# A change to a kernel

A Trainium2 kernel in raw Bass. Each change is traced through the code before it is run; then its result is given, and at the end why.

## The inputs

From the reference program:

~~~python
kernel_name = 'mk_gnn_preln_d1_gnn_r8_a14c38'
_drawn_inputs = setup_inputs
def setup_inputs(seed: int=0):
    np.random.seed(seed)
    _w = jnp.asarray
    def _rec_inputs():
        import jax
        import jax.numpy as jnp
        _gk = jax.random.key(seed)
        x = -0.000202 + 1 * jax.random.normal(jax.random.fold_in(_gk, 1), (6250, 128), jnp.float32)
        _s = jax.random.randint(jax.random.fold_in(_gk, 2), (50000,), 0, 6250, jnp.int32)
        _d = jax.random.randint(jax.random.fold_in(_gk, 3), (50000,), 0, 6250, jnp.int32)
        _loop = jnp.arange(6250, dtype=jnp.int32)
        src = jnp.concatenate([_s, _d, _loop])
        dst = jnp.concatenate([_d, _s, _loop])
        _o = jnp.argsort(dst, stable=True)
        src = src[_o]
        dst = dst[_o]
        edge_attr_128 = -8.16379e-05 + 0.999858 * jax.random.normal(jax.random.fold_in(_gk, 12), (106250, 128), jnp.float32)
        return (x, src, dst, edge_attr_128)
    x, src, dst, edge_attr_128 = _rec_inputs()
    def _L0_gnn_setup():
        import jax, jax.numpy as jnp
        import numpy as np
        N_NODES = 6250
        N_EDGES = 100000
        F_X = 128
        F_E = 128
        HIDDEN = 512
        F_OUT = 128
        key = jax.random.key(seed)
        k1, k2, k3, k4, k5, k6 = jax.random.split(key, 6)
        nodes = jax.random.normal(k1, (N_NODES, F_X), dtype=jnp.float32)
        edge_attr = jax.random.normal(k2, (N_EDGES, F_E), dtype=jnp.float32)
        senders = jax.random.randint(k3, (N_EDGES,), 0, N_NODES, dtype=jnp.int32)
        receivers = jax.random.randint(k4, (N_EDGES,), 0, N_NODES, dtype=jnp.int32)
        W1 = jax.random.normal(k5, (F_E + F_X, HIDDEN), dtype=jnp.float32) * (1.0 / np.sqrt(F_E + F_X))
        b1 = jnp.zeros((HIDDEN,), dtype=jnp.float32)
        W2 = jax.random.normal(k6, (HIDDEN, F_OUT), dtype=jnp.float32) * (1.0 / np.sqrt(HIDDEN))
        b2 = jnp.zeros((F_OUT,), dtype=jnp.float32)
        return {'nodes': nodes, 'edge_attr': edge_attr, 'senders': senders, 'receivers': receivers, 'W1': W1, 'b1': b1, 'W2': W2, 'b2': b2}
    _L0_gnn_all = _L0_gnn_setup()
    _L0_gnn_in = {k: v for k, v in _L0_gnn_all.items() if k in ('W1', 'b1', 'W2', 'b2')}
    del _L0_gnn_all
    return {'x': x, 'src': src, 'dst': dst, 'edge_attr_128': edge_attr_128, 'L0_gnn_W1': _L0_gnn_in['W1'], 'L0_gnn_b1': _L0_gnn_in['b1'], 'L0_gnn_W2': _L0_gnn_in['W2'], 'L0_gnn_b2': _L0_gnn_in['b2']}
def setup_inputs(seed=0):
    import zlib
    import numpy as np
    out = dict(_drawn_inputs(seed))
    spreads = {'L0_gnn_b1': (0.0, 0.1), 'L0_gnn_b2': (0.0, 0.1)}
    factors = {}
    for name, (base, spread) in spreads.items():
        noise = np.random.default_rng([zlib.crc32(name.encode()), seed]).standard_normal(out[name].shape)
        drawn = base * np.exp(spread * noise) if base else spread * noise
        out[name] = jnp.asarray(drawn.astype(out[name].dtype))
    for name, factor in factors.items():
        out[name] = (out[name] * factor).astype(out[name].dtype)
    return out
~~~

## The kernel

This version passes the check below. Parts that the changes do not touch are left out, as marked.

~~~python
from contextlib import ExitStack
import concourse.bass as bass
from concourse import mybir
P = 128
F32 = mybir.dt.float32
F32R = mybir.dt.float32r
I32 = mybir.dt.int32
ALU = mybir.AluOpType
ACT = mybir.ActivationFunctionType
AX_X = mybir.AxisListType.X
G = 3
CHUNK = P * G
W = 32
TILES = 4
ROUND = TILES * CHUNK
RING = 8
HOTS = 8
BLOCK = 2 * P
SLACK = 3 * CHUNK
WIDE = 512
CLEARS = 8
def graph_layer(nc, x, dst, edge_attr, W1, b1, W2, b2, out):
    N, F = x.shape
    E = edge_attr.shape[0]
    H = W1.shape[1]
    HT = H // P
    MEAN = E // N
    FULL = E // CHUNK
    REST = E - FULL * CHUNK
    GR = 7
    KREST = REST // GR
    NR = FULL // TILES
    NROUNDS = NR + 1
    NB = -(-N // BLOCK)
    NLAST = N - (NB - 1) * BLOCK
    NWIDE = -(-(N + W) // WIDE)
    CC = FULL - 2 * P
# ... lines 38 to 40 left out
    def rounds_by(b):
        if b >= NB - 1:
            return NROUNDS
        need = MEAN * BLOCK * (b + 1) + SLACK
        return min(-(-need // ROUND), NR)
    for b in range(NB - 1):
        assert ROUND * rounds_by(b) - SLACK >= MEAN * BLOCK * (b + 1) or rounds_by(b) == NROUNDS
    ROUNDS = [list(range(rounds_by(b - 1) if b else 0, rounds_by(b))) for b in range(NB)]
    assert max(len(r) for r in ROUNDS) <= 4
    def chunks_of(r):
        return [FULL] if r == NR else list(range(r * TILES, (r + 1) * TILES))
    def chunks_by(b):
        return min(rounds_by(b) * TILES, FULL) + (rounds_by(b) == NROUNDS)
    def width(b):
        return NLAST // 2 if isinstance(b, int) and b == NB - 1 else P
    ONES = 3
    NS = (NB + ONES) // 2
    assert (NB - ONES) % 2 == 0
    def blocks_of(s):
        if isinstance(s, int) and s < ONES:
            return [s]
        return [s * 2 - ONES, s * 2 - ONES + 1]
    def start_of(s):
        return s * BLOCK if isinstance(s, int) and s < ONES else s * (2 * BLOCK) - ONES * BLOCK
    def group_of(b):
        return b if b < ONES else (b + ONES) // 2
    def group1(k):
        b = k - 1
        return group_of(b) if b >= 0 and blocks_of(group_of(b))[-1] == b else None
    def group2(k):
        return group1(k - 1)
    EARLY = ONES
    FLAG = 19
    assert group1(FLAG) is not None and group2(FLAG) is None
    def cols_of(s):
        return sum(2 * width(b) for b in blocks_of(s))
    def place(b):
        first = BLOCK if b >= ONES and (b - ONES) % 2 else 0
        return slice(first, first + 2 * width(b))
    with ExitStack() as ctx:
        def sb(name, shape, dt=F32):
            return ctx.enter_context(nc.sbuf_tensor(name, shape, dt))
        def sem(name):
            return ctx.enter_context(nc.semaphore(name))
# ... lines 85 to 88 left out
        xs = sb("xs", [P, NB, 2 * F])
        onehot = sb("onehot", [P, HOTS, TILES * G, W])
        relA = sb("relA", [P, CHUNK])
        relB = sb("relB", [P, CHUNK])
# ... lines 93 to 97 left out
        colB = sb("colB", [P, 8])
# ... lines 99 to 105 left out
        ident = sb("ident", [P, P])
        sums = sb("sums", [P, 2, 4 * F])
        w1 = sb("w1", [P, 2, H])
        w1_hi = sb("w1_hi", [P, 2, H], F32R)
        w1_lo = sb("w1_lo", [P, 2, H], F32R)
# ... lines 111 to 124 left out
        hidden = sb("hidden", [P, HT, 2 * BLOCK])
        outrow = sb("outrow", [P, 2, 2 * F])
        early = hidden[:, :, :].rearrange("p t n -> p (t n)").bitcast(I32)
        dstA = early[:, 0:CHUNK]
        dstB = early[:, CHUNK:2 * CHUNK]
# ... lines 130 to 136 left out
        bank = [ctx.enter_context(nc.psum_tensor(f"bank{i}", [P, 512], F32)) for i in range(8)]
        sums_ps = bank[0]
        turn_ps = bank[1]
        tr_ps = bank[2]
        hid_ps = [bank[3], bank[4], bank[6], bank[7]]
        out_ps = bank[5]
        row_ps = bank[5]
        last_ps = turn_ps
        misc_ps = bank[7]
        dst_landed = [sem(f"dst_landed{i}") for i in range(4)]
        x_first_landed = sem("x_first_landed")
        x_next_landed = sem("x_next_landed")
        x_landed = [sem(f"x_landed{i}") for i in range(4)]
        x_last_landed = sem("x_last_landed")
        b1_landed = sem("b1_landed")
        b2_landed = sem("b2_landed")
        w1_landed = sem("w1_landed")
        w2_landed = sem("w2_landed")
        edges_landed = [sem(f"edges_landed{i}") for i in range(RING)]
        const_step = sem("const_step")
        ident_ready = sem("ident_ready")
        limit_ready = sem("limit_ready")
        iota_i_ready = sem("iota_i_ready")
        iota_ready = sem("iota_ready")
        agg_cleared = sem("agg_cleared")
        rel_ready = sem("rel_ready")
        rel_turned = sem("rel_turned")
        rel_copied = sem("rel_copied")
        bases_turned = sem("bases_turned")
        bases_ready = sem("bases_ready")
# ... lines 167 to 182 left out
        w1_hi_ready = sem("w1_hi_ready")
        w1_ready = sem("w1_ready")
# ... lines 185 to 189 left out
        hidden_summed = sem("hidden_summed")
        hidden_ready = sem("hidden_ready")
# ... lines 192 to 210 left out
        x_v = x[0:(NB - 1) * BLOCK, :].rearrange("(b p j) f -> p b (j f)", p=P, j=2)
# ... lines 212 to 216 left out
        def _(sp):
            def load(r):
                if r >= RING:
                    sp.wait_ge(round_summed, r - RING + 1)
                slot = r % RING
                if r == NR:
                    sp.dma_start(edges[0:KREST, slot, 0:GR * F], rest_v).then_inc(edges_landed[slot], 16)
                else:
                    sp.dma_start(edges[:, slot, :].rearrange("p (t n) -> p t n", t=TILES),
                                 rounds_v[:, r, :, :]).then_inc(edges_landed[slot], 16)
            def load_x(b):
                if b - 3 >= 4:
                    sp.wait_ge(x_landed[b % 4], 16 * ((b - 3) // 4))
                sp.dma_start(xs[:, b, :], x_v[:, b, :]).then_inc(x_landed[b % 4], 16)
            def store(n, s):
                sp.wait_ge(out_added, n + 1)
                bs = blocks_of(s)
                if isinstance(s, int) and s == NS - 1:
                    sp.dma_start(out_v[:, bs[0], :], outrow[:, 0, :]).then_inc(stored, 16)
                    sp.wait_ge(last_added, 1 if n < NS else 2)
                    sp.dma_start(out_last_v, outrow[0:width(NB - 1), 1, :]).then_inc(stored, 16)
                elif len(bs) == 1:
                    sp.dma_start(out_v[:, s, :], outrow[:, s % 2, :]).then_inc(stored_one[s % 2] if n < NS else stored, 16)
                else:
                    sp.dma_start(out_v[:, bass.ds(bs[0], 2), :], outrow[:, :, :]).then_inc(stored, 16)
            sp.dma_start(dstA[:, :], dst[0:P * CHUNK].rearrange("(c e) -> c e", e=CHUNK)).then_inc(dst_landed[0], 16)
            load(0)
            load(1)
            sp.dma_start(w1[:, :, :], W1.rearrange("(t p) h -> p t h", p=P)).then_inc(w1_landed, 16)
            load(2)
            sp.dma_start(xs[:, 1:3, :], x_v[:, 1:3, :]).then_inc(x_next_landed, 16)
            load(3)
            load(4)
            sp.dma_start(w2[:, :, :], W2.rearrange("(t p) f -> p t f", p=P)).then_inc(w2_landed, 16)
            for r in range(5, RING):
                load(r)
            for k in range(NB):
                if 3 <= k + 3 < NB - 1:
                    load_x(k + 3)
                if k + 3 == NB - 1:
                    sp.dma_start(xs[0:NLAST // 2, NB - 1, :], x_last_v).then_inc(x_last_landed, 16)
                early = k <= EARLY + 1
                if early and group2(k - 1) is not None:
# ... lines 260 to 265 left out
            store(NS - 2, NS - 2)
            sp.wait_ge(flag_ready, 1)
            again = sp.value_load(flag[0:1, 0:1], min_val=0, max_val=1)
            store(NS - 1, NS - 1)
            sp.wait_ge(stored, 16 * (NS - ONES + 1))
            with sp.If(again > 0):
                with sp.Fori(0, FULL) as c:
                    sp.wait_ge(wide_summed, c * NWIDE + 1)
                    sp.dma_start(edges[:, 0:1, 0:G * F], chunks_v[:, bass.ds(c, 1), :]).then_inc(wide_landed, 16)
                sp.wait_ge(wide_summed, FULL * NWIDE + 1)
                sp.dma_start(edges[0:KREST, 0, 0:GR * F], rest_v).then_inc(wide_landed, 16)
# ... lines 277 to 283 left out
        def _(pool):
            def spread(b):
                w, par = width(b), b % 2
                pool.wait_ge(stats_ready, b + 1)
                if b >= 2:
                    pool.wait_ge(xn_ready, b - 1)
                nc.gpsimd.tensor_scalar(var[0:w, par, :], meanvar[0:w, par, :, 1], 1e-5, None,
                                        ALU.add).then_inc(var_ready, 1)
                nc.gpsimd.tensor_scalar(negmean[0:w, par, :], meanvar[0:w, par, :, 0], -1.0, None,
                                        ALU.mult).then_inc(var_ready, 1)
                pool.wait_ge(var_ready, 2 * b + 2)
                nc.gpsimd.tensor_tensor(rstd[0:w, par, :], var[0:w, par, :], power[0:w, :], ALU.pow).then_inc(pow_ready, 1)
                pool.wait_ge(pow_ready, b + 1)
                nc.gpsimd.tensor_tensor(shift[0:w, par, :], negmean[0:w, par, :], rstd[0:w, par, :],
                                        ALU.mult).then_inc(rstd_ready, 1)
            nc.gpsimd.memset(ident[:, :], 0.0).then_inc(const_step, 1)
            nc.gpsimd.iota(iota_i[:, 0:WIDE], [[1, WIDE]], base=0, channel_multiplier=0).then_inc(iota_i_ready, 1)
            for i in range(3):
                nc.gpsimd.iota(limit_i[:, i:i + 1], [[0, 1]], base=i * P * CHUNK - SLACK,
                               channel_multiplier=CHUNK).then_inc(const_step, 1)
            nc.gpsimd.memset(power[:, :], -0.5).then_inc(const_step, 1)
            pool.wait_ge(const_step, 5)
            nc.gpsimd.affine_select(out=ident[:, :], in_=ident[:, :], compare_op=ALU.not_equal, fill=1.0,
                                    base=0, pattern=[[-1, P]], channel_multiplier=1).then_inc(ident_ready, 1)
            nc.gpsimd.tensor_copy(limit[:, :], limit_i[:, :]).then_inc(limit_ready, 1)
            n = NWIDE * WIDE // CLEARS
            def clear(first, last):
                for i in range(first, last):
                    nc.gpsimd.memset(aggT[:, i * n:(i + 1) * n], 0.0).then_inc(agg_cleared, 1)
            clear(0, 1)
            pool.wait_ge(rel_ready, 1)
            clear(1, 6)
            pool.wait_ge(rel_ready, 4)
            spread(0)
            clear(6, CLEARS)
            for b in range(1, NB):
                spread(b)
        @block.scalar
        def _(act):
            act.dma_start(xs[:, 0, :], x_v[:, 0, :]).then_inc(x_first_landed, 16)
            act.dma_start(dstB[:, :], dst[P * CHUNK:2 * P * CHUNK].rearrange("(c e) -> c e", e=CHUNK)
                          ).then_inc(dst_landed[1], 16)
            act.dma_start(dstC[:, :], dst[2 * P * CHUNK:FULL * CHUNK].rearrange("(c e) -> c e", e=CHUNK)
                          ).then_inc(dst_landed[2], 16)
            act.dma_start(dstD[:, :], dst[FULL * CHUNK:E].rearrange("(a e) -> a e", a=1)).then_inc(dst_landed[3], 16)
            act.dma_start(b1_row[:, :], b1.rearrange("(t p) -> t p", p=P)).then_inc(b1_landed, 16)
            act.dma_start(b2_all[:, :], b2.partition_broadcast(P)).then_inc(b2_landed, 16)
            def normalise(b):
                w, par = width(b), b % 2
                act.wait_ge(rstd_ready, b + 1)
                if b >= 2:
                    act.wait_ge(h_turned, b - 1)
                for j in range(2):
                    ins = nc.scalar.activation(xn[0:w, par, j, :], xs[0:w, b, j * F:(j + 1) * F], ACT.Relu,
                                               bias=shift[0:w, par, j:j + 1], scale=rstd[0:w, par, j:j + 1])
                ins.then_inc(xn_ready, 1)
            def h_out(b):
                w = width(b)
                act.wait_ge(h_turned, b + 1)
                nc.scalar.activation(hT_hi[:, b * BLOCK:b * BLOCK + 2 * w], tr_ps[:, 0:2 * w],
                                     ACT.Copy).then_inc(hT_hi_ready, 1)
            def copy_sums(k):
                act.wait_ge(round_summed, rounds_by(k))
                if k >= 2:
                    act.wait_ge(sums_turned, k - 1)
                rows, n = (W, F) if k == NB - 1 else (P, len(ROUNDS[k]) * F)
                nc.scalar.activation(sums[0:rows, k % 2, 0:n], sums_ps[0:rows, 0:n], ACT.Copy).then_inc(sums_copied, 1)
            def round_agg(b, added, halves, n):
                act.wait_ge(agg_added, added)
                if not (isinstance(n, int) and n == 0):
                    act.wait_ge(hidden_summed, n * HT)
                nc.scalar.activation(agg_hi[:, halves].rearrange("f (j p) -> f j p", j=2),
                                     aggT[:, bass.ds(b * BLOCK, halves.stop - halves.start)
                                          ].rearrange("f (p j) -> f j p", j=2), ACT.Copy).then_inc(agg_hi_ready, 1)
            def relu(n, s):
                cols = cols_of(s)
                for t in range(HT):
                    act.wait_ge(hidden_summed, n * HT + t + 1)
                    if t == 0 and not (isinstance(n, int) and n == 0):
                        act.wait_ge(out_summed, n)
                    nc.scalar.activation(hidden[:, t, 0:cols], hid_ps[t][:, 0:cols], ACT.Relu,
                                         bias=b1_col[:, t:t + 1]).then_inc(hidden_ready, 1)
            act.wait_ge(iota_i_ready, 1)
            nc.scalar.activation(iota[:, :], iota_i[:, 0:WIDE], ACT.Copy).then_inc(iota_ready, 1)
            act.wait_ge(w1_landed, 16)
            nc.scalar.activation(w1_hi[:, :, :], w1[:, :, :], ACT.Copy).then_inc(w1_hi_ready, 1)
            normalise(0)
            act.wait_ge(rel_turned, 3)
            act.wait_ge(rel_copied, 5)
            nc.scalar.activation(b1_col[:, :], misc_ps[:, 96:96 + HT], ACT.Copy).then_inc(b1_ready, 1)
            h_out(0)
            copy_sums(0)
            act.wait_ge(b1_ready, 1)
            for k in range(1, NB):
                early = k <= EARLY
                if 2 <= k <= EARLY + 1:
                    h_out(k - 1)
                if k >= EARLY + 2:
                    h_out(k)
                if not early:
                    copy_sums(k)
                if k == EARLY + 1:
                    h_out(k)
                round_agg(k - 1, chunks_by(k - 1), place(k - 1), group_of(k - 1))
                if group1(k) is not None:
                    relu(group1(k), group1(k))
                if k == 1:
                    normalise(1)
                if early:
                    copy_sums(k)
                    normalise(k + 1)
                if k == EARLY:
                    normalise(k + 2)
                if not early and k + 2 < NB:
                    normalise(k + 2)
            round_agg(NB - 1, FULL + 1, place(NB - 1), NS - 1)
            relu(NS - 1, NS - 1)
            act.wait_ge(flag_ready, 1)
            again = act.value_load(flag[0:1, 0:1], min_val=0, max_val=1)
            with act.If(again > 0):
                act.wait_ge(wide_added, FULL * NWIDE + NWIDE + 1)
                def again_group(n, s):
                    act.wait_ge(stored, 16 * (n - ONES + 1))
                    for i, b in enumerate(blocks_of(s)):
                        round_agg(b, FULL + 1, slice(i * BLOCK, i * BLOCK + 2 * width(b)), n)
                    relu(n, s)
# ... lines 410 to 415 left out
        def _(dve):
            links = [0]
            def link(ins):
                links[0] += 1
                ins.then_inc(vec_step, 1)
                dve.wait_ge(vec_step, links[0])
            def build(r):
                if r >= HOTS:
                    dve.wait_ge(round_summed, r - HOTS + 1)
                slot = r % HOTS
                if r == NR:
                    hot, of, p = onehot[0:KREST, slot, 0:GR, :], relT_rest[0:KREST, :], KREST
                else:
                    hot, p = onehot[:, slot, :, :], P
                    of = relT[:, r * TILES:(r + 1) * TILES, :].rearrange("p c g -> p (c g)")
                n = of.shape[-1]
                nc.vector.tensor_tensor(hot, of.unsqueeze(2).to_broadcast([p, n, W]),
                                        iota[0:p, 0:W].unsqueeze(1).to_broadcast([p, n, W]),
                                        ALU.is_equal).then_inc(onehot_ready, 1)
            def stats(b):
                w, par = width(b), b % 2
                if b == 0:
                    dve.wait_ge(x_first_landed, 16)
                elif b < 3:
                    dve.wait_ge(x_next_landed, 16)
                elif b == NB - 1:
                    dve.wait_ge(x_last_landed, 16)
                else:
                    dve.wait_ge(x_landed[b % 4], 16 * ((b - 3) // 4 + 1))
                for j in range(2):
                    nc.vector.bn_stats(halves[0:w, par, j, :], xs[0:w, b, j * F:(j + 1) * F]).then_inc(halves_ready, 1)
                if b >= 2:
                    dve.wait_ge(rstd_ready, b - 1)
                dve.wait_ge(halves_ready, 2 * b + 2)
                for j in range(2):
                    ins = nc.vector.bn_aggr(meanvar[0:w, par, j, :], halves[0:w, par, j, :])
                ins.then_inc(stats_ready, 1)
            def add_b2(b):
                w = width(b)
                dve.wait_ge(xn_ready, b + 1)
                if b == 0:
                    dve.wait_ge(b2_landed, 16)
                r = xs[0:w, b, :].rearrange("p (j f) -> p j f", j=2)
                nc.vector.tensor_tensor(r, r, b2_all[0:w, :].unsqueeze(1).to_broadcast([w, 2, F]),
                                        ALU.add).then_inc(residual_ready, 1)
            def rest_of_h(b):
                w = width(b)
                dve.wait_ge(hT_hi_ready, b + 1)
                cols = slice(b * BLOCK, b * BLOCK + 2 * w)
                nc.vector.tensor_tensor(hT_lo[:, cols], tr_ps[:, 0:2 * w], hT_hi[:, cols].bitcast(F32),
                                        ALU.subtract).then_inc(hT_lo_ready, 1)
            def rest_of_agg(n, b, halves):
                dve.wait_ge(agg_hi_ready, n + 1)
                split = lambda t: t.rearrange("f (j p) -> f j p", j=2)
                nc.vector.tensor_tensor(split(agg_lo[:, halves]),
                                        aggT[:, bass.ds(b * BLOCK, halves.stop - halves.start)
                                             ].rearrange("f (p j) -> f j p", j=2),
                                        split(agg_hi[:, halves].bitcast(F32)), ALU.subtract).then_inc(agg_lo_ready, 1)
            def finish(n, s):
# ... lines 475 to 495 left out
                else:
                    ins = nc.vector.tensor_tensor(outrow[:, :, :], out_ps[:, :].rearrange("p (b f) -> p b f", b=2),
                                                  xs[:, bass.ds(bs[0], 2), :], ALU.add)
                ins.then_inc(out_added, 1)
            def load_bases(k):
                first, last = (chunks_by(k - 1) if k else 0), chunks_by(k)
                _, bases = nc.values_load_multi_w_load_instructions(
                    base_tab[0:1, first:last], engines=[dve.engine], min_val=0, max_val=N - 1,
                    skip_runtime_bounds_check_because="clamped when written")
                return bases
            def add_sums(k, bases):
                first, last = (chunks_by(k - 1) if k else 0), chunks_by(k)
                dve.wait_ge(sums_turned, k + 1)
                if k:
                    dve.wait_ge(agg_added, first)
                order = list(range(first, last, 2)) + list(range(first + 1, last, 2))
                for n, c in enumerate(order):
                    if c == first + 1:
                        dve.wait_ge(agg_added, first + n)
                    win = aggT[:, bass.ds(bases[c - first], W)]
                    at = (c - first) * W
                    nc.vector.tensor_tensor(win, turn_ps[:, at:at + W], win, ALU.add).then_inc(agg_added, 1)
            def relative(i, d, col, rel):
                dve.wait_ge(dst_landed[i], 16)
                link(nc.vector.tensor_copy(col[:, 0:1], d[:, 0:1]))
                nc.vector.tensor_scalar(rel[:, :], d[:, :], col[:, 0:1], None, ALU.subtract).then_inc(rel_ready, 1)
            def turned_ab(i, done, first=0, last=P):
                nc.vector.tensor_copy(
                    relT[:, i * P + first:i * P + last, :].rearrange("p c g -> p g c"),
                    hid_ps[i][:, 0:G * P].rearrange("p (g c) -> p g c", c=P)[:, :, first:last]).then_inc(done, 1)
            def turned_cd(done):
                nc.vector.tensor_copy(relT[:, 2 * P:FULL, :].rearrange("p c g -> p g c"),
                                      misc_ps[:, 0:G * CC].rearrange("p (g c) -> p g c", c=CC)).then_inc(done, 1)
                nc.vector.tensor_copy(relT_rest[0:KREST, :], misc_ps[0:KREST, 64:64 + GR]).then_inc(done, 1)
            def overrun_top(col, rel):
                link(nc.vector.tensor_reduce(col[:, 1:2], rel[:, :], AX_X, ALU.max))
            def overrun_low(col, rel):
                link(nc.vector.tensor_reduce(col[:, 2:3], rel[:, :], AX_X, ALU.min))
            def overrun_limit(col, lim):
                if lim is None:
                    link(nc.vector.tensor_scalar(col[:, 3:4], col[:, 0:1], float(-MEAN), float(FULL * CHUNK - SLACK),
                                                 ALU.mult, ALU.add))
                else:
                    link(nc.vector.scalar_tensor_tensor(col[:, 3:4], col[:, 0:1], float(-MEAN), lim, ALU.mult, ALU.add))
                link(nc.vector.scalar_tensor_tensor(col[:, 4:5], col[:, 2:3], -1.0, col[:, 3:4], ALU.mult, ALU.max))
                nc.vector.scalar_tensor_tensor(col[:, 5:6], col[:, 1:2], float(-(W - 1)), col[:, 4:5], ALU.add,
                                               ALU.max).then_inc(overrun_ready, 1)
            relative(0, dstA, colA, relA)
            dve.wait_ge(rel_turned, 1)
            turned_ab(0, rel_copied, 0, 4 * TILES)
            dve.wait_ge(rel_copied, 1)
            dve.wait_ge(iota_ready, 1)
            for r in ROUNDS[0]:
                build(r)
            turned_ab(0, rel_copied, 4 * TILES, P)
            relative(1, dstB, colB, relB)
            relative(2, dstC, colC, relC)
            relative(3, dstD, colD, relD)
            dve.wait_ge(bases_turned, 1)
            nc.vector.tensor_scalar(base_tab[:, 0:P], row_ps[0:1, 0:P], 0.0, float(N - 1), ALU.max,
                                    ALU.min).then_inc(bases_ready, 1)
            stats(0)
            dve.wait_ge(w1_hi_ready, 1)
            nc.vector.tensor_tensor(w1_lo[:, :, :], w1[:, :, :], w1_hi[:, :, :].bitcast(F32),
                                    ALU.subtract).then_inc(w1_ready, 1)
            dve.wait_ge(rel_turned, 2)
            turned_ab(1, rel_copied)
            dve.wait_ge(rel_turned, 3)
            turned_cd(rel_copied)
            dve.wait_ge(bases_turned, 2)
            nc.vector.tensor_scalar(base_tab[:, P:FULL], row_ps[0:1, P:FULL], 0.0, float(N - 1), ALU.max,
                                    ALU.min).then_inc(bases_ready, 1)
            nc.vector.tensor_scalar(base_tab[:, FULL:FULL + 1], colD[:, 0:1], 0.0, float(N - 1), ALU.max,
                                    ALU.min).then_inc(bases_ready, 1)
            rest_of_h(0)
            dve.wait_ge(rel_copied, 5)
            build(ROUNDS[1][0])
            stats(1)
            stats(2)
            dve.wait_ge(bases_ready, 3)
            bases = load_bases(0)
            for k in range(1, NB):
                if 2 <= k <= EARLY + 1:
                    rest_of_h(k - 1)
                if k == 1:
                    dve.wait_ge(agg_cleared, CLEARS)
                add_sums(k - 1, bases)
                if k >= EARLY + 1:
                    rest_of_h(k)
                if k == 1:
                    for r in ROUNDS[1][1:]:
                        build(r)
                rest_of_agg(k - 1, k - 1, place(k - 1))
                if k + 1 < NB:
# ... lines 590 to 641 left out
            with dve.If(again > 0):
# ... lines 643 to 655 left out
                def wide(c, of, p, g):
                    with dve.Fori(0, NWIDE) as j:
                        n = c * NWIDE + j
                        dve.wait_ge(wide_added, n + 1)
                        nc.vector.tensor_scalar(wide_dst[0:p, 0:g], of, wide_base[0:p, bass.ds(j, 1)], None,
                                                ALU.subtract).then_inc(wide_dst_ready, 1)
                        dve.wait_ge(wide_dst_ready, n + 1)
                        dve.wait_ge(wide_summed, n + 1)
# ... lines 664 to 673 left out
                def again_group(n, s):
                    for i, b in enumerate(blocks_of(s)):
                        rest_of_agg(NB + b, b, slice(i * BLOCK, i * BLOCK + 2 * width(b)))
                    finish(n, s)
# ... lines 678 to 680 left out
                    again_group(NS + s, s)
                again_group(2 * NS - 1, NS - 1)
        @block.tensor
        def _(pe):
            def turn_ab(i, rel):
                for g in range(G):
                    ins = nc.tensor.transpose(hid_ps[i][:, g * P:(g + 1) * P], rel[:, g:CHUNK:G], ident[:, :])
                return ins
            def turn_cd():
                for g in range(G):
                    nc.tensor.transpose(misc_ps[:, g * CC:(g + 1) * CC], relC[:, g:CHUNK:G], ident[0:CC, 0:CC])
                for g in range(GR):
                    ins = nc.tensor.transpose(misc_ps[0:KREST, 64 + g:65 + g], relD[0:1, g:REST:GR], ident[0:1, 0:1])
                return ins
            def turn_column_a(i):
                return nc.tensor.transpose(row_ps[0:1, 0:P], colA[:, i:i + 1], ident[:, :])
            def turn_columns_bc(i):
                nc.tensor.transpose(row_ps[0:1, P:2 * P], colB[:, i:i + 1], ident[:, :])
                return nc.tensor.transpose(row_ps[0:1, 2 * P:FULL], colC[:, i:i + 1], ident[0:CC, 0:CC])
            def sum_rounds(k, first=0, last=4):
                if k >= 1 and first == 0:
                    pe.wait_ge(sums_copied, k)
                for i, r in list(enumerate(ROUNDS[k]))[first:last]:
                    slot, hots = r % RING, r % HOTS
                    cols = slice(i * F, (i + 1) * F)
                    pe.wait_ge(edges_landed[slot], 16 * (r // RING + 1))
                    pe.wait_ge(onehot_ready, r + 1)
                    if r == NR:
                        for g in range(GR):
                            ins = nc.tensor.matmul(sums_ps[0:W, cols], onehot[0:KREST, hots, g, :],
                                                   edges[0:KREST, slot, g * F:(g + 1) * F], start=(g == 0),
                                                   stop=(g == GR - 1))
                    else:
                        for g in range(G):
                            for t in range(TILES):
                                e = t * G + g
                                ins = nc.tensor.matmul(sums_ps[t * W:(t + 1) * W, cols], onehot[:, hots, e, :],
                                                       edges[:, slot, e * F:(e + 1) * F], start=(g == 0),
                                                       stop=(g == G - 1))
                    ins.then_inc(round_summed, 1)
            def turn_sums(k):
                pe.wait_ge(sums_copied, k + 1)
                if k >= 1:
                    pe.wait_ge(agg_added, chunks_by(k - 1))
                rows = W if k == NB - 1 else P
                for i in range(len(ROUNDS[k])):
                    ins = nc.tensor.transpose(turn_ps[:, i * F:i * F + rows], sums[0:rows, k % 2, i * F:(i + 1) * F],
                                              ident[0:rows, 0:rows])
                ins.then_inc(sums_turned, 1)
            def turn_x(b):
                w, par = width(b), b % 2
                pe.wait_ge(xn_ready, b + 1)
                if b >= 1:
                    pe.wait_ge(hT_lo_ready, b)
                for j in range(2):
                    ins = nc.tensor.transpose(tr_ps[:, j * w:(j + 1) * w], xn[0:w, par, j, :], ident[0:w, 0:w])
                ins.then_inc(h_turned, 1)
            def layer1_h(n, s):
                cols = cols_of(s)
                here = bass.ds(start_of(s), cols)
                if not (isinstance(n, int) and n == 0):
                    pe.wait_ge(hidden_ready, n * HT)
                if isinstance(n, int) and n < NS:
                    pe.wait_ge(hT_lo_ready, blocks_of(s)[-1] + 1)
                for t in range(HT):
                    to = slice(t * P, (t + 1) * P)
                    products = ((w1_hi, hT_hi), (w1_hi, hT_lo), (w1_lo, hT_hi))
                    for i, (wt, v) in enumerate(products):
                        nc.tensor.matmul(hid_ps[t][:, 0:cols], wt[:, 1, to], v[:, here], start=(i == 0), stop=False)
            def layer1_agg(n, s, done):
                cols = cols_of(s)
                pe.wait_ge(agg_lo_ready, done)
                for t in range(HT):
                    to = slice(t * P, (t + 1) * P)
                    products = ((w1_hi, agg_hi), (w1_hi, agg_lo), (w1_lo, agg_hi))
                    for i, (wt, v) in enumerate(products):
                        ins = nc.tensor.matmul(hid_ps[t][:, 0:cols], wt[:, 0, to], v[:, 0:cols], start=False, stop=(i == 2))
                    ins.then_inc(hidden_summed, 1)
            def layer2(n, s):
                if not (isinstance(n, int) and n == 0):
                    pe.wait_ge(out_added, n)
                ends = isinstance(s, int) and s == NS - 1
                at = 0
                for i, b in enumerate(blocks_of(s)):
                    w = width(b)
                    o = last_ps if ends and i else out_ps[:, 2 * i * F:2 * (i + 1) * F]
                    if ends and i and n >= NS:
                        pe.wait_ge(last_added, 1)
                    for j in range(2):
                        for t in range(HT):
                            if i == 0 and j == 0:
                                pe.wait_ge(hidden_ready, n * HT + t + 1)
                            ins = nc.tensor.matmul(o[0:w, j * F:(j + 1) * F], hidden[:, t, at:at + w], w2[:, t, :],
                                                   start=(t == 0), stop=(t == HT - 1))
                        at += w
                    if ends and i == 0:
                        ins.then_inc(out_summed, 1)
                ins.then_inc(last_summed if ends else out_summed, 1)
            pe.wait_ge(ident_ready, 1)
            pe.wait_ge(rel_ready, 1)
            turn_ab(0, relA).then_inc(rel_turned, 1)
            turn_column_a(0).then_inc(bases_turned, 1)
            sum_rounds(0, 0, 2)
            pe.wait_ge(rel_ready, 2)
            turn_ab(1, relB).then_inc(rel_turned, 1)
            pe.wait_ge(rel_ready, 4)
            pe.wait_ge(b1_landed, 16)
            nc.tensor.transpose(misc_ps[:, 96:96 + HT], b1_row[:, :], ident[0:HT, 0:HT])
            turn_cd().then_inc(rel_turned, 1)
            pe.wait_ge(bases_ready, 1)
            turn_columns_bc(0).then_inc(bases_turned, 1)
            sum_rounds(0, 2, 3)
            turn_x(0)
            sum_rounds(0, 3, 4)
            turn_sums(0)
            for k in range(1, NB):
                one, two = group1(k), group2(k)
                if k == 1:
                    pe.wait_ge(w1_ready, 1)
                    pe.wait_ge(rel_copied, 5)
                    pe.wait_ge(b1_ready, 1)
                if k == 2:
                    pe.wait_ge(w2_landed, 16)
                    pe.wait_ge(bases_ready, 2)
                if k == FLAG + 1:
                    pe.wait_ge(over_read, 1)
                if k <= EARLY:
                    sum_rounds(k, 0, 1)
                    if two is not None:
                        layer2(two, two)
                        sum_rounds(k, 1, 2)
                    layer1_h(one, one)
                    layer1_agg(one, one, blocks_of(one)[-1] + 1)
                    sum_rounds(k, 1 if two is None else 2, 4)
                    turn_x(k)
                    turn_sums(k)
                else:
                    sum_rounds(k)
                    if k == EARLY + 1:
                        turn_x(k)
                    if two is not None:
                        layer2(two, two)
                    if one is not None:
                        layer1_h(one, one)
                    turn_sums(k)
                    if k + 1 < NB:
# ... lines 827 to 839 left out
            with pe.If(again > 0):
# ... lines 841 to 845 left out
                pe.wait_ge(wide_copied, 4)
                nc.tensor.transpose(row_ps[0:1, 0:P], colA[:, 0:1], ident[:, :]).then_inc(wide_summed, 1)
                def wide(c, kp, gs):
                    with pe.Fori(0, NWIDE) as j:
                        n = c * NWIDE + j
                        pe.wait_ge(wide_landed, 16 * (c + 1))
                        pe.wait_ge(wide_hot_ready, n + 1)
                        for g in range(gs):
                            ins = nc.tensor.matmul(sums_ps[:, :], edges[0:kp, 0, g * F:(g + 1) * F],
                                                   wide_hot[0:kp, g * WIDE:(g + 1) * WIDE], start=(g == 0),
                                                   stop=(g == gs - 1))
                        ins.then_inc(wide_summed, 1)
# ... lines 858 to 860 left out
                def again_group(n, s):
                    layer1_h(n, s)
                    layer1_agg(n, s, NB + blocks_of(s)[-1] + 1)
                    layer2(n, s)
# ... lines 865 to 869 left out
_INS = ["x", "dst", "edge_attr_128", "L0_gnn_W1", "L0_gnn_b1", "L0_gnn_W2", "L0_gnn_b2"]
def kernel(**inputs):
# ... lines 872 to 877 left out
    for name in _INS:
        a = _np.ascontiguousarray(inputs[name])
        arrays[f"in_{name}"] = a
        args.append(nc.dram_tensor(f"in_{name}", a.shape, _mybir.dt.from_np(a.dtype), kind="ExternalInput").ap())
    out = nc.dram_tensor("out_rows", inputs["x"].shape, F32, kind="ExternalOutput").ap()
# ... lines 883 to 886 left out
~~~

## The check

Each version is built for the chip and then run in the instruction-level simulator with its race detector on. The run must end, and the outputs must be finite and agree with the reference within bounds. A version can fail by a data race, a semaphore race, a deadlock, NaN or inf, wrong values, a read of memory that it has not written, or a refusal by the build. The simulator fills memory that was never written with NaN and refuses most reads of bytes that still belong to an earlier tile.

## Change 1, to the kernel above

~~~diff
--- before.py
+++ after.py
@@ -74,6 +74,8 @@
     assert group1(FLAG) is not None and group2(FLAG) is None
     def cols_of(s):
         return sum(2 * width(b) for b in blocks_of(s))
+    def alone(s):
+        return isinstance(s, int) and s < ONES
     def place(b):
         first = BLOCK if b >= ONES and (b - ONES) % 2 else 0
         return slice(first, first + 2 * width(b))
@@ -142,7 +144,12 @@
         out_ps = bank[5]
         row_ps = bank[5]
         last_ps = turn_ps
-        misc_ps = bank[7]
+        rel_ps = [hid_ps[0], turn_ps]
+        misc_ps = bank[5][:, 384:512]
+        def hidden_of(s, t):
+            if alone(s):
+                return hid_ps[2 * (s % 2) + t // 2][:, (t % 2) * BLOCK:(t % 2 + 1) * BLOCK]
+            return hid_ps[t][:, 0:cols_of(s)]
         dst_landed = [sem(f"dst_landed{i}") for i in range(4)]
         x_first_landed = sem("x_first_landed")
         x_next_landed = sem("x_next_landed")
@@ -150,7 +157,7 @@
         x_last_landed = sem("x_last_landed")
         b1_landed = sem("b1_landed")
         b2_landed = sem("b2_landed")
-        w1_landed = sem("w1_landed")
+        w1_landed = [sem(f"w1_landed{i}") for i in range(2)]
         w2_landed = sem("w2_landed")
         edges_landed = [sem(f"edges_landed{i}") for i in range(RING)]
         const_step = sem("const_step")
@@ -228,6 +235,8 @@
                 if b - 3 >= 4:
                     sp.wait_ge(x_landed[b % 4], 16 * ((b - 3) // 4))
                 sp.dma_start(xs[:, b, :], x_v[:, b, :]).then_inc(x_landed[b % 4], 16)
+            def load_w1(half):
+                sp.dma_start(w1[:, half, :], W1[half * P:(half + 1) * P, :]).then_inc(w1_landed[half], 16)
             def store(n, s):
                 sp.wait_ge(out_added, n + 1)
                 bs = blocks_of(s)
@@ -241,10 +250,11 @@
                     sp.dma_start(out_v[:, bass.ds(bs[0], 2), :], outrow[:, :, :]).then_inc(stored, 16)
             sp.dma_start(dstA[:, :], dst[0:P * CHUNK].rearrange("(c e) -> c e", e=CHUNK)).then_inc(dst_landed[0], 16)
             load(0)
+            load_w1(1)
+            sp.dma_start(xs[:, 1:3, :], x_v[:, 1:3, :]).then_inc(x_next_landed, 16)
             load(1)
-            sp.dma_start(w1[:, :, :], W1.rearrange("(t p) h -> p t h", p=P)).then_inc(w1_landed, 16)
+            load_w1(0)
             load(2)
-            sp.dma_start(xs[:, 1:3, :], x_v[:, 1:3, :]).then_inc(x_next_landed, 16)
             load(3)
             load(4)
             sp.dma_start(w2[:, :, :], W2.rearrange("(t p) f -> p t f", p=P)).then_inc(w2_landed, 16)
@@ -310,13 +320,12 @@
             def clear(first, last):
                 for i in range(first, last):
                     nc.gpsimd.memset(aggT[:, i * n:(i + 1) * n], 0.0).then_inc(agg_cleared, 1)
-            clear(0, 1)
-            pool.wait_ge(rel_ready, 1)
-            clear(1, 6)
-            pool.wait_ge(rel_ready, 4)
+            clear(0, 2)
             spread(0)
+            clear(2, 6)
+            spread(1)
             clear(6, CLEARS)
-            for b in range(1, NB):
+            for b in range(2, NB):
                 spread(b)
         @block.scalar
         def _(act):
@@ -361,40 +370,37 @@
                     act.wait_ge(hidden_summed, n * HT + t + 1)
                     if t == 0 and not (isinstance(n, int) and n == 0):
                         act.wait_ge(out_summed, n)
-                    nc.scalar.activation(hidden[:, t, 0:cols], hid_ps[t][:, 0:cols], ACT.Relu,
+                    nc.scalar.activation(hidden[:, t, 0:cols], hidden_of(s, t), ACT.Relu,
                                          bias=b1_col[:, t:t + 1]).then_inc(hidden_ready, 1)
+            def round_w1(half):
+                act.wait_ge(w1_landed[half], 16)
+                nc.scalar.activation(w1_hi[:, half, :], w1[:, half, :], ACT.Copy).then_inc(w1_hi_ready, 1)
             act.wait_ge(iota_i_ready, 1)
             nc.scalar.activation(iota[:, :], iota_i[:, 0:WIDE], ACT.Copy).then_inc(iota_ready, 1)
-            act.wait_ge(w1_landed, 16)
-            nc.scalar.activation(w1_hi[:, :, :], w1[:, :, :], ACT.Copy).then_inc(w1_hi_ready, 1)
             normalise(0)
-            act.wait_ge(rel_turned, 3)
+            round_w1(1)
+            h_out(0)
+            round_w1(0)
+            normalise(1)
             act.wait_ge(rel_copied, 5)
+            act.wait_ge(bases_ready, 2)
             nc.scalar.activation(b1_col[:, :], misc_ps[:, 96:96 + HT], ACT.Copy).then_inc(b1_ready, 1)
-            h_out(0)
+            h_out(1)
             copy_sums(0)
+            normalise(2)
             act.wait_ge(b1_ready, 1)
             for k in range(1, NB):
                 early = k <= EARLY
-                if 2 <= k <= EARLY + 1:
-                    h_out(k - 1)
-                if k >= EARLY + 2:
+                if k >= 2:
                     h_out(k)
                 if not early:
                     copy_sums(k)
-                if k == EARLY + 1:
-                    h_out(k)
                 round_agg(k - 1, chunks_by(k - 1), place(k - 1), group_of(k - 1))
                 if group1(k) is not None:
                     relu(group1(k), group1(k))
-                if k == 1:
-                    normalise(1)
                 if early:
                     copy_sums(k)
-                    normalise(k + 1)
-                if k == EARLY:
-                    normalise(k + 2)
-                if not early and k + 2 < NB:
+                if k + 2 < NB:
                     normalise(k + 2)
             round_agg(NB - 1, FULL + 1, place(NB - 1), NS - 1)
             relu(NS - 1, NS - 1)
@@ -522,11 +528,15 @@
             def turned_ab(i, done, first=0, last=P):
                 nc.vector.tensor_copy(
                     relT[:, i * P + first:i * P + last, :].rearrange("p c g -> p g c"),
-                    hid_ps[i][:, 0:G * P].rearrange("p (g c) -> p g c", c=P)[:, :, first:last]).then_inc(done, 1)
+                    rel_ps[i][:, 0:G * P].rearrange("p (g c) -> p g c", c=P)[:, :, first:last]).then_inc(done, 1)
             def turned_cd(done):
                 nc.vector.tensor_copy(relT[:, 2 * P:FULL, :].rearrange("p c g -> p g c"),
                                       misc_ps[:, 0:G * CC].rearrange("p (g c) -> p g c", c=CC)).then_inc(done, 1)
                 nc.vector.tensor_copy(relT_rest[0:KREST, :], misc_ps[0:KREST, 64:64 + GR]).then_inc(done, 1)
+            def rest_of_w1(half):
+                dve.wait_ge(w1_hi_ready, 2 - half)
+                nc.vector.tensor_tensor(w1_lo[:, half, :], w1[:, half, :], w1_hi[:, half, :].bitcast(F32),
+                                        ALU.subtract).then_inc(w1_ready, 1)
             def overrun_top(col, rel):
                 link(nc.vector.tensor_reduce(col[:, 1:2], rel[:, :], AX_X, ALU.max))
             def overrun_low(col, rel):
@@ -541,46 +551,46 @@
                 nc.vector.scalar_tensor_tensor(col[:, 5:6], col[:, 1:2], float(-(W - 1)), col[:, 4:5], ALU.add,
                                                ALU.max).then_inc(overrun_ready, 1)
             relative(0, dstA, colA, relA)
+            stats(0)
             dve.wait_ge(rel_turned, 1)
             turned_ab(0, rel_copied, 0, 4 * TILES)
             dve.wait_ge(rel_copied, 1)
             dve.wait_ge(iota_ready, 1)
-            for r in ROUNDS[0]:
-                build(r)
+            build(0)
+            build(1)
+            relative(1, dstB, colB, relB)
             turned_ab(0, rel_copied, 4 * TILES, P)
-            relative(1, dstB, colB, relB)
             relative(2, dstC, colC, relC)
             relative(3, dstD, colD, relD)
+            rest_of_w1(1)
+            rest_of_h(0)
             dve.wait_ge(bases_turned, 1)
             nc.vector.tensor_scalar(base_tab[:, 0:P], row_ps[0:1, 0:P], 0.0, float(N - 1), ALU.max,
                                     ALU.min).then_inc(bases_ready, 1)
-            stats(0)
-            dve.wait_ge(w1_hi_ready, 1)
-            nc.vector.tensor_tensor(w1_lo[:, :, :], w1[:, :, :], w1_hi[:, :, :].bitcast(F32),
-                                    ALU.subtract).then_inc(w1_ready, 1)
+            for r in ROUNDS[0][2:]:
+                build(r)
+            stats(1)
+            rest_of_w1(0)
             dve.wait_ge(rel_turned, 2)
             turned_ab(1, rel_copied)
             dve.wait_ge(rel_turned, 3)
+            dve.wait_ge(bases_turned, 2)
             turned_cd(rel_copied)
-            dve.wait_ge(bases_turned, 2)
             nc.vector.tensor_scalar(base_tab[:, P:FULL], row_ps[0:1, P:FULL], 0.0, float(N - 1), ALU.max,
                                     ALU.min).then_inc(bases_ready, 1)
             nc.vector.tensor_scalar(base_tab[:, FULL:FULL + 1], colD[:, 0:1], 0.0, float(N - 1), ALU.max,
                                     ALU.min).then_inc(bases_ready, 1)
-            rest_of_h(0)
+            stats(2)
             dve.wait_ge(rel_copied, 5)
             build(ROUNDS[1][0])
-            stats(1)
-            stats(2)
+            rest_of_h(1)
             dve.wait_ge(bases_ready, 3)
             bases = load_bases(0)
             for k in range(1, NB):
-                if 2 <= k <= EARLY + 1:
-                    rest_of_h(k - 1)
                 if k == 1:
                     dve.wait_ge(agg_cleared, CLEARS)
                 add_sums(k - 1, bases)
-                if k >= EARLY + 1:
+                if k >= 2:
                     rest_of_h(k)
                 if k == 1:
                     for r in ROUNDS[1][1:]:
@@ -684,7 +694,7 @@
         def _(pe):
             def turn_ab(i, rel):
                 for g in range(G):
-                    ins = nc.tensor.transpose(hid_ps[i][:, g * P:(g + 1) * P], rel[:, g:CHUNK:G], ident[:, :])
+                    ins = nc.tensor.transpose(rel_ps[i][:, g * P:(g + 1) * P], rel[:, g:CHUNK:G], ident[:, :])
                 return ins
             def turn_cd():
                 for g in range(G):
@@ -736,26 +746,31 @@
                     ins = nc.tensor.transpose(tr_ps[:, j * w:(j + 1) * w], xn[0:w, par, j, :], ident[0:w, 0:w])
                 ins.then_inc(h_turned, 1)
             def layer1_h(n, s):
-                cols = cols_of(s)
-                here = bass.ds(start_of(s), cols)
-                if not (isinstance(n, int) and n == 0):
+                here = bass.ds(start_of(s), cols_of(s))
+                if isinstance(n, int) and n == 2:
+                    pe.wait_ge(hidden_ready, HT)
+                elif not isinstance(n, int) or n > 2:
                     pe.wait_ge(hidden_ready, n * HT)
                 if isinstance(n, int) and n < NS:
                     pe.wait_ge(hT_lo_ready, blocks_of(s)[-1] + 1)
                 for t in range(HT):
                     to = slice(t * P, (t + 1) * P)
+                    opens = t % 2 == 0 or not alone(s)
                     products = ((w1_hi, hT_hi), (w1_hi, hT_lo), (w1_lo, hT_hi))
                     for i, (wt, v) in enumerate(products):
-                        nc.tensor.matmul(hid_ps[t][:, 0:cols], wt[:, 1, to], v[:, here], start=(i == 0), stop=False)
+                        nc.tensor.matmul(hidden_of(s, t), wt[:, 1, to], v[:, here], start=(opens and i == 0), stop=False)
             def layer1_agg(n, s, done):
                 cols = cols_of(s)
                 pe.wait_ge(agg_lo_ready, done)
                 for t in range(HT):
                     to = slice(t * P, (t + 1) * P)
+                    closes = t % 2 == 1 or not alone(s)
                     products = ((w1_hi, agg_hi), (w1_hi, agg_lo), (w1_lo, agg_hi))
                     for i, (wt, v) in enumerate(products):
-                        ins = nc.tensor.matmul(hid_ps[t][:, 0:cols], wt[:, 0, to], v[:, 0:cols], start=False, stop=(i == 2))
-                    ins.then_inc(hidden_summed, 1)
+                        ins = nc.tensor.matmul(hidden_of(s, t), wt[:, 0, to], v[:, 0:cols], start=False,
+                                               stop=(closes and i == 2))
+                    if closes:
+                        ins.then_inc(hidden_summed, 2 if alone(s) else 1)
             def layer2(n, s):
                 if not (isinstance(n, int) and n == 0):
                     pe.wait_ge(out_added, n)
@@ -780,27 +795,34 @@
             pe.wait_ge(rel_ready, 1)
             turn_ab(0, relA).then_inc(rel_turned, 1)
             turn_column_a(0).then_inc(bases_turned, 1)
-            sum_rounds(0, 0, 2)
+            sum_rounds(0, 0, 1)
+            turn_x(0)
             pe.wait_ge(rel_ready, 2)
             turn_ab(1, relB).then_inc(rel_turned, 1)
+            pe.wait_ge(rel_copied, 2)
+            pe.wait_ge(w1_ready, 1)
+            layer1_h(0, 0)
+            sum_rounds(0, 1, 2)
             pe.wait_ge(rel_ready, 4)
             pe.wait_ge(b1_landed, 16)
+            pe.wait_ge(bases_ready, 1)
             nc.tensor.transpose(misc_ps[:, 96:96 + HT], b1_row[:, :], ident[0:HT, 0:HT])
             turn_cd().then_inc(rel_turned, 1)
-            pe.wait_ge(bases_ready, 1)
             turn_columns_bc(0).then_inc(bases_turned, 1)
             sum_rounds(0, 2, 3)
-            turn_x(0)
+            turn_x(1)
+            layer1_h(1, 1)
             sum_rounds(0, 3, 4)
+            pe.wait_ge(rel_copied, 3)
             turn_sums(0)
             for k in range(1, NB):
                 one, two = group1(k), group2(k)
                 if k == 1:
-                    pe.wait_ge(w1_ready, 1)
+                    pe.wait_ge(w1_ready, 2)
+                if k == 2:
+                    pe.wait_ge(w2_landed, 16)
                     pe.wait_ge(rel_copied, 5)
                     pe.wait_ge(b1_ready, 1)
-                if k == 2:
-                    pe.wait_ge(w2_landed, 16)
                     pe.wait_ge(bases_ready, 2)
                 if k == FLAG + 1:
                     pe.wait_ge(over_read, 1)
@@ -809,15 +831,14 @@
                     if two is not None:
                         layer2(two, two)
                         sum_rounds(k, 1, 2)
-                    layer1_h(one, one)
                     layer1_agg(one, one, blocks_of(one)[-1] + 1)
                     sum_rounds(k, 1 if two is None else 2, 4)
-                    turn_x(k)
+                    turn_x(k + 1)
                     turn_sums(k)
+                    if k == 1:
+                        layer1_h(2, 2)
                 else:
                     sum_rounds(k)
-                    if k == EARLY + 1:
-                        turn_x(k)
                     if two is not None:
                         layer2(two, two)
                     if one is not None:
~~~

### Trace

1. Hunks in order.
 - `alone(s)`: true for the int groups 0, 1, 2.
 - `rel_ps = [hid_ps[0], turn_ps]` (banks 3, 1); `misc_ps = bank[5][:, 384:512]` (was bank 7); `hidden_of` packs two t into a bank for lone groups.
 - `w1_landed` becomes two semaphores; SP loads w1 by halves, and `xs[:, 1:3]` earlier.
 - Pool: both `rel_ready` waits go; order becomes clear(0,2), spread(0), clear(2,6), spread(1), clear(6,8).
 - ACT: `round_w1` halves; h_out(0), normalise(1), h_out(1), normalise(2) precede the loop; the loop has h_out(k) for k>=2 and normalise(k+2).
 - DVE: stats(0) early, `rest_of_w1`, reordered prologue, rest_of_h(1) before the loop.
 - PE: layer1_h(0), (1), (2) hoisted; turn_x one step earlier; waits moved; `hidden_summed` raised by 2.

2. Constants: FULL=276, REST=266, KREST=38, CC=20, NB=25, NS=14, HT=4. rounds_by(0..3)=4, 7, 10, 13. group1(1..3)=0, 1, 2; group1(4)=None; group1(5)=3.

3. Halves of w1: do they match the old layout? `w1[:, half, :]` takes `W1[half*P:(half+1)*P, :]`, the same as `"(t p) h -> p t h"`. ACT runs round_w1(1) and then round_w1(0); `rest_of_w1` waits `2 - half`, so 1 for half 1 and 2 for half 0. layer1_h reads `wt[:, 1, to]` after `w1_ready` 1; layer1_agg reads half 0 after `w1_ready` 2 at k==1. Each reader has its producer.

4. Bank 5 now holds row_ps cols 0:276 and misc cols 384:484 (0:60, 64:71, 96:100 inside the slice). The Trainium skill's PSUM page makes two engines on one bank and quadrant a collision even at disjoint columns, so every pair needs an order.
 - PE `turn_column_a` then DVE's read of row_ps, `bases_ready` 1. PE now waits `bases_ready` 1 ahead of the b1 transpose.
 - PE turn_cd, turn_columns_bc; DVE waits `rel_turned` 3 and `bases_turned` 2 before turned_cd, so PE is finished in the bank.
 - ACT reads b1 after `rel_copied` 5 and `bases_ready` 2, past both kinds of DVE read. The third base_tab write reads colD, in SBUF.
 - The next PE write is layer2(0) at k==2, after `rel_copied` 5, `b1_ready` 1 and `bases_ready` 2.
 No pair is left open.

5. Banks 3 and 1. turn_ab(0) writes bank 3; DVE reads it twice (`rel_copied` 1, 2); PE waits `rel_copied` 2 before layer1_h(0,0), whose targets are banks 3 and 4. turn_ab(1) writes bank 1; DVE's copy raises it to 3; PE waits 3 before turn_sums(0). The DVE order gives 1, 2 (ab 0), 3 (ab 1), 4, 5 (cd), as the waits assume.

6. Packed accumulation: does t=1 keep or lose data? For group 0, t=0 has `start` at i=0 on bank 3 cols 0:256, which clears the bank's bits over all 128 partitions. t=1, cols 256:512, never starts; its bits are clear, so its first product overwrites and the next two add. t=2 starts bank 4. The PSUM page describes this idiom for groups on disjoint columns. layer1_agg uses start=False throughout. Between layer1_h(0) and layer1_agg(0) at k=1, PE writes banks 0, 1, 2, 5, 6, 7 only, so no start clears banks 3 and 4. Group 1 is in banks 6 and 7, which nothing printed uses earlier now that misc has moved. The stop on t odd closes the bank before relu reads it; last_mm has no effect on the chip.

7. Hidden counts: layer1_agg gives 2 at t=1 and 2 at t=3, still 4 a group. relu t=0 waits 1 and is met at 2, when both halves of bank 3 are done; PE is then in bank 4. relu t=2 waits 3, met at 4. `round_agg` waits n*4, met only when the whole group is summed. Consistent.

8. layer1_h(2,2) at k=1 rewrites banks 3 and 4 after `hidden_ready` 4, all of relu(0). layer1_agg(2) comes at k=3; at k=2 the hidden banks see only group 1 in banks 6 and 7. Group 3 at k=5 waits `hidden_ready` 12, freeing all four. In the repeat pass n>=14 waits n*4, with no special case.

9. Prologue deadlock, by hand. PE: round 0, then turn_x(0) needs xn_ready 1 from stats(0), spread(0), normalise(0), all early. PE layer1_h(0,0) needs hT_lo_ready 1; DVE reaches rest_of_h(0) after relative(3) and rest_of_w1(1), needing only ACT's round_w1(1) and h_out(0), which follow normalise(0). DVE's rest_of_w1(0) needs round_w1(0), which ACT issues before normalise(1). normalise(1) needs stats(1), before rest_of_w1(0) on DVE, and spread(1). PE then does cd, bc and round 2; turn_x(1) has xn_ready 2 and hT_lo_ready 1. layer1_h(1,1) needs hT_lo_ready 2: ACT passes `rel_copied` 5 and `bases_ready` 2, then h_out(1); DVE passes stats(2), build(4), rest_of_h(1). build(2) and build(3) precede all this. No cycle.

10. k=1: PE sums round 4, waits agg_lo_ready 1; DVE does add_sums(0), builds 5 and 6, rest_of_agg(0); ACT does round_agg(0), relu(0), copy_sums(1). PE runs turn_x(2) with xn_ready 3 from normalise(2), then turn_sums(1), then blocks in layer1_h(2,2) for hT_lo_ready 3. Does DVE get there? add_sums(1) needs sums_turned 2, already given; rest_of_h(2) needs ACT's h_out(2) at k=2, behind normalise(3). That needs stats(3), among left-out DVE lines; the later steps normalise(k+2) at k, so stats(k+2) by step k is implied, and load_x(3) is SP's first act at its k=0. Builds in between, for rounds through 9, need round_summed at most 2, which PE has reached.

11. k=2, 3, 4: turn_x(3) needs normalise(3) and rest_of_h(2); turn_x(4) at k=3 needs normalise(4) from k=2 and rest_of_h(3). h_out(4) at k=4 meets h_turned 5. The old h_out(5) at k=5 shows that turn_x(5) stays in the left-out part of k=4. normalise covers 0 to 24 once each: 0, 1, 2, then 3 to 24 for k=1 to 22. tr_ps reuse is held by hT_lo_ready b.

12. Removed Pool waits: did they protect memory? The old clear(1,6) followed only rel_ready 1; dstA and dstB are views of `hidden`, not aggT. clear(6,8) now follows stats_ready 2, issued on DVE after relative(3), so its former order remains. spread(b) has its own stats and xn waits, and `const_step` 5 covers power. add_sums still waits `agg_cleared` 8.

13. relu(0) overwrites dstA and dstB: it follows agg_added 16, hence all relative() reads on DVE. xn and rstd reuse in normalise(2) and (3) is held by h_turned 1 and 2 and by spread's xn_ready waits.

14. Weighing: no fault was found on a printed line. The riskiest new access is the unstarted t=1 matmul in a shared bank, closed by `opens` at t=0 clearing the whole bank and by separate banks for group 1. Left over are the position of stats(3) and how the simulator treats a start and a stop on different columns of one bank. The forecast is a pass.

Verdict before the run: it passes the check (chance of passing: 84 in 100).

### Result

The version passed the check.

## Why change 1 passed

A near version failed with a data race:

~~~text
PsumBankConflict: PSUM bank conflict (core 0): DVE READ(bank5) and the earlier PE WRITE(bank5) both use PSUM bank 5, partitions 0-31, and nothing orders them: the earlier instruction is PE instruction #57 and engine DVE is only synchronized with PE instructions through #56.
Prior Instruction I-3998 :  PE Matmult out=[dt.float32@bank5_set+128:[[512, 1], [1, 128]]] in=[dt.float32@ident_set:[[128, 128], [1, 128]], dt.float32@colB_set:[[8, 128], [1, 1]]] start_tensor_calc=True stop_tensor_calc=True is_transpose=True tile_size=(128, 32) tile_position=(0, 0) 
[cut]
~~~

From that version to this one (the hunks that bear on the fault; 4 others are left out):

~~~diff
--- before.py
+++ after.py
@@ -379,8 +382,8 @@
             h_out(0)
             round_w1(0)
-            act.wait_ge(rel_turned, 3)
+            normalise(1)
             act.wait_ge(rel_copied, 5)
+            act.wait_ge(bases_ready, 2)
             nc.scalar.activation(b1_col[:, :], misc_ps[:, 96:96 + HT], ACT.Copy).then_inc(b1_ready, 1)
-            normalise(1)
             h_out(1)
             copy_sums(0)
@@ -572,6 +575,6 @@
             turned_ab(1, rel_copied)
             dve.wait_ge(rel_turned, 3)
+            dve.wait_ge(bases_turned, 2)
             turned_cd(rel_copied)
-            dve.wait_ge(bases_turned, 2)
             nc.vector.tensor_scalar(base_tab[:, P:FULL], row_ps[0:1, P:FULL], 0.0, float(N - 1), ALU.max,
                                     ALU.min).then_inc(bases_ready, 1)
~~~

The tightest place is bank 5, which now holds both `row_ps` and `misc_ps = bank[5][:, 384:512]`. The deciding rule is in the Trainium skill's PSUM page: two engines on one bank and quadrant collide even at disjoint columns. The message applies the same rule.

PE issues `turn_cd()`, whose last transpose raises `rel_turned` to 3, and then `turn_columns_bc(0)`, whose first transpose writes colB at column 128. The near version let DVE enter `turned_cd(rel_copied)` after `rel_turned` 3 alone. The message fits: DVE was synchronized through PE #56, and #57 is the colB transpose. The DVE read is not printed, but the only reads that the near version issues between `dve.wait_ge(rel_turned, 3)` and `dve.wait_ge(bases_turned, 2)` are the `turned_cd` copies of `misc_ps`. This version puts `dve.wait_ge(bases_turned, 2)` first, so both column transposes are finished before DVE reads.

In the kernel before the change, `turned_cd` also preceded that wait, but `misc_ps = bank[7]` kept the two apart.

ACT's b1 read has the matching guard, `act.wait_ge(bases_ready, 2)`, which places it after DVE's last read of `row_ps` in the prologue. The near version lacked it too; that pair was not named, and no run with only that wait removed is shown.

The packed hidden banks hold because only even t starts, so odd t meets cleared bits and overwrites.

On a chip. No chip run of this version is shown, and a pass in the simulator leaves that open.

The trace in hindsight. The forecast was right. Step 4 decided it: it listed the prologue pairs in bank 5 and closed the PE–DVE pair with "DVE waits `rel_turned` 3 and `bases_turned` 2 before turned_cd", the wait whose later place failed in the near version.

Step 10 inferred `stats(3)` and the later builds, which lie in left-out DVE lines, and step 11 inferred `turn_x(5)` from the old `h_out(5)`. The pass settles for the simulator that no hang follows there, and that a start and stop on different columns of one bank are accepted. Step 14's choice of riskiest access, the unstarted t=1 matmul, is sound but is not where the near version broke.

To carry over. When scratch moves into a PSUM bank that another buffer uses, list every engine's accesses to the whole bank and check that each read waits for the last earlier PE write there, not only for the write of its own columns.
